# A change to a kernel

A Trainium2 kernel in raw Bass. Each change is traced through the code before it is run; then its result is given, and at the end why.

## The inputs

From the reference program:

~~~python
kernel_name = 'mk_xattn_ffn_d1_seqx_r2_c08a36'
~~~

The reference program's inputs, by name, type and shape:

~~~text
x: float32 [8, 512, 512]
ctx_1024: float32 [8, 120, 512]
mask_BxS2_ik0: int32 [8, 120]
L0_xattn_Wq: float32 [512, 512]
L0_xattn_bq: float32 [512]
L0_xattn_Wk: float32 [512, 512]
L0_xattn_bk: float32 [512]
L0_xattn_Wv: float32 [512, 512]
L0_xattn_bv: float32 [512]
L0_xattn_Wo: float32 [512, 512]
L0_xattn_bo: float32 [512]
L0_ffn_w_gate: float32 [2048, 512]
L0_ffn_w_up: float32 [2048, 512]
L0_ffn_w_down: float32 [512, 2048]
~~~

## The kernel

This version passes the check below. Parts that the changes do not touch are left out, as marked.

~~~python
from contextlib import ExitStack
import numpy as np
import concourse.bass as bass
from concourse import mybir
F32 = mybir.dt.float32
F32R = mybir.dt.float32r
F16 = mybir.dt.float16
BF16 = mybir.dt.bfloat16
I32 = mybir.dt.int32
ALU = mybir.AluOpType
ACT = mybir.ActivationFunctionType
AX_X = mybir.AxisListType.X
P = 128
B, S, D = 8, 512, 512
SK = 120
H, DH = 16, 32
F = 2048
KC = D // P
TT = S // P
HG = 4
G = H // HG
NS = B * G
FU = F // 512
UNITS = 3 * FU
CHUNKS = 2 * UNITS
# ... lines 26 to 71 left out
def build(nc, x, ctx_t, mask_row, mask_col, wq, wk, wv, wo, bq, bk, bv, bo, w_all, out):
    with ExitStack() as stack:
# ... lines 74 to 88 left out
        wq_hi = sb("wq_hi", [P, G, KC, P], F32R)
        wq_lo = sb("wq_lo", [P, G, KC, P], F32R)
        wk_sb = sb("wk_sb", [P, G, KC, P])
        wv_sb = sb("wv_sb", [P, G, KC, P])
        xn_hi = [sb("xn_hi0", [P, KC, S], F32R)]
        xn_lo = [sb("xn_lo0", [P, KC, S], F32R)]
        assert cursor[0] - region_w == UNITS * 4096
        w_tern, _ = place("w_tern", [P, UNITS, KC, 512], BF16, region_w)
# ... lines 97 to 115 left out
        ctx_k = sb("ctx_k", [P, 2, KC, P])
# ... lines 117 to 125 left out
        mask_in_rows, at = place("mask_in_rows", [P, B, P], I32, region_a)
        mask_in_cols, at = place("mask_in_cols", [P, B], I32, at)
        assert at <= region_a + half_a
        wq_sb, _ = place("wq_sb", [P, G, KC * P], F32, region_a + half_a)
        wo_sb, _ = place("wo_sb", [P, KC, D], F32, region_a + 3 * half_a)
# ... lines 131 to 144 left out
        drop = sb("drop", [P, B, P])
        keep = sb("keep", [P, P])
        keep_key = sb("keep_key", [P, B])
        keep_head = sb("keep_head", [P, B, DH])
        kept = sb("kept", [P, B])
        none_kept = sb("none_kept", [P, B])
        per_kept = sb("per_kept", [P, B])
# ... lines 152 to 162 left out
        ident = sb("ident", [P, P])
        ident16 = sb("ident16", [P, P], F16)
        ones = sb("ones", [P, P])
# ... lines 166 to 172 left out
        bv_sb = sb("bv_sb", [P, D])
# ... lines 174 to 185 left out
        w_sums = sb("w_sums", [P, CHUNKS])
        w_mean = sb("w_mean", [P, 3])
# ... lines 188 to 195 left out
        bank = [stack.enter_context(nc.psum_tensor(f"bank{i}", [P, 512], F32)) for i in range(8)]
        SC, PJ, OX, PV, DEN = bank[0:4], bank[4], bank[5], bank[6], bank[7]
        GB, UB, YB = bank[0:2], bank[2:4], bank[6:8]
        x1_d = nc.dram_tensor("x1_d", [NS, P, D], F32)
        w_d = nc.dram_tensor("w_d", [UNITS, P, KC * 512], BF16)
        def sem(name):
            return stack.enter_context(nc.semaphore(name))
        mask_in, bias_in, bv_in, bo_in = sem("mask_in"), sem("bias_in"), sem("bv_in"), sem("bo_in")
# ... lines 204 to 208 left out
        ctx_loaded = [sem(f"ctx_loaded{k}") for k in range(2)]
# ... lines 210 to 215 left out
        w_tern_in = [sem(f"w_tern_in{u}") for u in range(UNITS)]
        xq_b_in = [sem(f"xq_b_in{k}") for k in range(4)]
# ... lines 218 to 224 stand in the diff
        wq_hi_out, xn_hi_out, q_hi_out, k_hi_out = sem("wq_hi_out"), sem("xn_hi_out"), sem("q_hi_out"), sem("k_hi_out")
        probs_out, z_out, zr_out, xq_out = sem("probs_out"), sem("z_out"), sem("zr_out"), sem("xq_out")
        w_round, w_t_out, w_abs_out = sem("w_round"), sem("w_t_out"), sem("w_abs_out")
        gate_out, hid_rounded, hid_cast = sem("gate_out"), sem("hid_rounded"), sem("hid_cast")
        ln1_step, xn_first = sem("ln1_step"), sem("xn_first")
        wq_lo_out, xn_lo_out, q_lo_out, k_lo_out = sem("wq_lo_out"), sem("xn_lo_out"), sem("q_lo_out"), sem("k_lo_out")
# ... lines 231 to 237 stand in the diff
        setup_dve, pick_out, w_step = sem("setup_dve"), sem("pick_out"), sem("w_step")
        last_turned = sem("last_turned")
# ... lines 240 to 248 left out
        def _(sp):
            x_tiles = x.rearrange("b (j p) d -> (b j) p d", p=P)
            out_tiles = out.rearrange("b (j p) d -> (b j) p d", p=P)
            def load_x(n):
                if n >= 4:
                    sp.wait_ge(xt_done, n - 3)
# ... lines 255 to 261 stand in the diff
                    sp.wait_ge(x1_out, t - 3)
                sp.dma_start(x_res[:, t % 4, :], x_tiles[t]).then_inc(res_loaded[t % 4], 16)
# ... lines 264 to 267 left out
            def load_raw(n):
                if n < 2:
                    sp.wait_ge(w_abs_out, CHUNKS)
# ... lines 271 to 310 left out
            def load_wk(m):
                sp.dma_start(wk_sb[:, m], wk[m]).then_inc(wk_in[m], 16)
            def load_wv(m):
                sp.dma_start(wv_sb[:, m], wv[m]).then_inc(wv_in[m], 16)
            for n in range(4):
# ... lines 316 to 330 stand in the diff
            load_wk(2)
            load_wv(2)
            load_x(6)
            load_ctx(1)
# ... lines 335 to 337 left out
            load_wv(3)
            for n in range(4):
                load_abs(n)
            def slot(s):
# ... lines 342 to 345 left out
                if s == 0:
                    sp.dma_start(bo_sb[:], bo.unsqueeze(0).broadcast_to([P, D])).then_inc(bo_in, 16)
                    sp.dma_start(wo_sb[:], wo.rearrange("(c p) n -> p c n", p=P)).then_inc(wo_in, 16)
                if 3 <= s < NS:
# ... lines 350 to 357 stand in the diff
                if 0 <= s - 7 < CHUNKS:
                    load_raw(s - 7)
                if 0 <= s - 9 < CHUNKS:
                    store_tern(s - 9)
                if s == 27:
                    sp.wait_ge(q_proj, NS - G)
# ... lines 364 to 370 stand in the diff
                    sp.wait_ge(xt_done, NS)
                    for k in range(4):
                        sp.wait_ge(x1_stored[k], 16)
                    for k in range(4):
                        load_norm(Lin(k), k)
                if s == 31:
                    turn_xq(Lin(0), 0, 0)
                    sp.wait_ge(q_proj, NS)
# ... lines 379 to 383 left out
            store_tern(CHUNKS - 1)
# ... lines 385 to 434 left out
        def _(pool):
            def rstd1_of(n):
                c = slice(n % 4, n % 4 + 1)
                pool.wait_ge(ln1_step, n * 2 + 2)
                nc.gpsimd.tensor_tensor(ve1[:, c], mv1[:, n % 4, 1:2], consts[:, 4:5], ALU.add).then_inc(rstd1_step, 1)
                pool.wait_ge(rstd1_step, n * 2 + 1)
                nc.gpsimd.tensor_tensor(rstd1[:, c], ve1[:, c], consts[:, 0:1], ALU.pow).then_inc(rstd1_step, 1)
            def norm1_apply(n):
                c = n % 4
                pool.wait_ge(rstd1_step, n * 2 + 2)
                nc.gpsimd.tensor_scalar(x_in[:, c, :], x_in[:, c, :], mv1[:, c, 0:1], rstd1[:, c:c + 1],
                                        ALU.subtract, ALU.mult).then_inc(xn_out, 1)
            def residual(t):
# ... lines 448 to 451 left out
                nc.gpsimd.tensor_tensor(x_res[:, four, :], x_res[:, four, :], bo_sb[:], ALU.add).then_inc(res_out, 1)
# ... lines 453 to 461 left out
                nc.gpsimd.tensor_tensor(att_lo[:, b % 2, m, :], rden[:], att_hi[:, b % 2, m, :].bitcast(F32),
                                        ALU.subtract).then_inc(att_lo_out, 1)
# ... lines 464 to 481 stand in the diff
                                        ALU.mult, ALU.add).then_inc(bv_out, 1)
            def spread_max(s):
# ... lines 484 to 488 left out
                nc.gpsimd.tensor_tensor(spread[:], mm[:].unsqueeze(1).broadcast_to([P, 16, 32]),
                                        near[:].unsqueeze(2).broadcast_to([P, 16, 32]), ALU.mult).then_inc(spread_out, 1)
            def norm2_root(t, four):
                c = slice(four, four + 1)
                pool.wait_ge(ln2_step, count(t * 2 + 2))
                nc.gpsimd.tensor_tensor(ve2[:, c], mv2[:, four, 1:2], consts[:, 4:5], ALU.add).then_inc(rstd2_step, 1)
# ... lines 495 to 502 left out
            def steps_of(t, four):
# ... lines 504 to 506 left out
                nc.gpsimd.tensor_tensor(s_gu[:, four, :], xs[:, four:four + 1].broadcast_to([P, 2]),
                                        w_mean[:, 0:2], ALU.mult).then_inc(s_gu_out, 1)
            nc.gpsimd.memset(ident[:], 0.0).then_inc(setup_pool, 1)
            nc.gpsimd.memset(ones[:], 1.0).then_inc(setup_pool, 1)
# ... lines 511 to 513 left out
            nc.gpsimd.affine_select(out=ident[:], in_=ident[:], compare_op=ALU.not_equal, fill=1.0, base=0,
                                    pattern=[[-1, P]], channel_multiplier=1).then_inc(setup_pool, 1)
            pool.wait_ge(setup_pool, 9)
            nc.gpsimd.tensor_copy(ident16[:], ident[:]).then_inc(setup_pool, 1)
            nc.gpsimd.memset(w_sums[:], 0.0).then_inc(setup_pool, 1)
            assert IDENT_DONE + 2 == POOL_SETUP
            rstd1_of(0)
            rstd1_of(1)
            pool.wait_ge(bias_in, 32)
            nc.gpsimd.tensor_scalar(bq_sb[:], bq_sb[:], DH ** -0.5, 0.0, ALU.mult, ALU.add).then_inc(setup_pool, 1)
            rstd1_of(2)
# ... lines 525 to 544 stand in the diff
                    residual(28)
                if s >= 28:
                    norm2_root(Lin(s - 28), s - 28)
# ... lines 548 to 556 stand in the diff
                slot(s)
            low_att(NS - 1)
# ... lines 559 to 570 left out
        def _(pe):
            def turn_x(n, where):
                if n < 4:
                    pe.wait_ge(xn_first, n + 1)
                else:
                    pe.wait_ge(xn_out, n - 3)
# ... lines 577 to 596 stand in the diff
                    pe.wait_ge(wq_lo_out, m + 1)
                if s == 0:
# ... lines 599 to 611 stand in the diff
                pe.wait_ge(k_lo_out, s + 1)
                for k, (k_part, q_part) in enumerate(((k_hi, q_hi), (k_hi, q_lo), (k_lo, q_hi))):
                    for hl in range(HG):
                        rows = slice(hl * DH, (hl + 1) * DH)
                        if k == 0 and s > 0:
                            pe.wait_ge(probs_out, (s - 1) * HG + hl + 1)
                        mm_ = nc.tensor.matmul(SC[hl][:], k_part[rows, four, :], q_part[rows, :], start=(k == 0),
                                               stop=(k == 2), tile_position=(hl * DH, 0))
                mm_.then_inc(scores, 1)
            def turn_max(s):
                pe.wait_ge(part_out, (s + 1) * (HG + 1))
                if s >= 2:
# ... lines 624 to 629 stand in the diff
                pe.wait_ge(spread_out, s + 1)
                for hl in range(HG):
                    rows = slice(hl * DH, (hl + 1) * DH)
                    nc.tensor.matmul(SC[hl][:], pick[rows, :], spread[rows].rearrange("p j t -> p (j t)"),
                                     start=False, stop=True, skip_group_check=True,
                                     tile_position=(hl * DH, 0)).then_inc(max_taken, 1)
            def value_product(s):
                four = s % 4
                pe.wait_ge(v_out, s + 1)
# ... lines 639 to 644 stand in the diff
                pe.wait_ge(m_out, min(s + 2, NS))
                for hl in range(HG):
                    mm_ = nc.tensor.matmul(DEN[hl * DH:(hl + 1) * DH, :], keep_head[0:SK, s // G, :],
                                           probs[0:SK, hl, :], start=True, stop=True, tile_position=(0, hl * DH))
                mm_.then_inc(pv_done, 1)
            O_PARTS = tuple((a, w, m) for a, w in ((att_hi, wo_hi), (att_hi, wo_lo), (att_lo, wo_hi)) for m in range(G))
            def project_o(t, where, first=0, last=len(O_PARTS)):
                b, j = t // TT, t % TT
                for k in range(first, last):
                    a_part, w_part, m = O_PARTS[k]
# ... lines 655 to 660 left out
                    mm_ = nc.tensor.matmul(where[:], a_part[:, b % 2, m, j * P:(j + 1) * P], w_part[:, m, :],
# ... lines 662 to 715 stand in the diff
                if u == 0:
# ... lines 717 to 724 left out
                for c in range(KC):
                    nc.tensor.matmul(gates[:], xq_b[:, four, c, :], w_tern[:, unit_place(u), c, :],
                                     start=(c == 0), stop=(c == KC - 1))
                    mm_ = nc.tensor.matmul(ups[:], xq_b[:, four, c, :], w_tern[:, unit_place(FU + u), c, :],
                                           start=(c == 0), stop=(c == KC - 1))
                mm_.then_inc(gu_done, 1)
            def down(t, quarter, four, two):
# ... lines 732 to 739 left out
                for c in range(KC):
                    mm_ = nc.tensor.matmul(YB[two][:], hid_t[:, four, quarter * KC + c, :],
# ... lines 742 to 745 left out
            def turn_last(half, where):
                pe.wait_ge(last_rounded[half], 1)
                halves = hid[:, (NS - 1) % 2, :].bitcast(F16)
                for c in range(8):
                    col = (half * 8 + c) * P
                    mm_ = nc.tensor.transpose(where[:, c * 64:(c + 1) * 64].bitcast(F16),
# ... lines 752 to 786 left out
            for u in range(FU):
                down(Lin(NS - 1), u, (NS - 1) % 4, (NS - 1) % 2)
        @block.scalar
        def _(act):
            def sum_abs(n):
                act.wait_ge(w_abs_in[n % 4], (n // 4) * 16 + 16)
                nc.scalar.activation(w_abs[:, n % 4, :], w_abs[:, n % 4, :], ACT.Abs,
                                     accum_out=w_sums[:, n:n + 1]).then_inc(w_abs_out, 1)
            def turned_x(n, where):
                b, j = n // TT, n % TT
                act.wait_ge(xt_done, n + 1)
                if b >= 2:
                    act.wait_ge(q_proj, (b - 1) * G)
# ... lines 800 to 806 stand in the diff
                    .then_inc(k_hi_out, 1)
            def projected_q(s, where):
                act.wait_ge(q_proj, s + 1)
                if s > 0:
                    act.wait_ge(scores, s)
                nc.scalar.activation(q_hi[:], where[:], ACT.Identity, bias=bq_sb[:, s % G:s % G + 1])\
                    .then_inc(q_hi_out, 1)
            def high_wo(m):
                act.wait_ge(wo_in, 16)
                nc.scalar.activation(wo_hi[:, m, :], wo_sb[:, m, :], ACT.Identity).then_inc(wo_hi_out, 1)
            def high_att(s):
                b, m = s // G, s % G
                act.wait_ge(den_step, s * 4 + 4)
# ... lines 820 to 840 left out
            def ternary(n):
                two = n % 2
                if n == 0:
                    act.wait_ge(w_step, 3)
                act.wait_ge(w_raw_in[two], (n // 2) * 16 + 16)
                which = n // (CHUNKS // 3)
# ... lines 847 to 853 left out
            def high_wq(m):
                act.wait_ge(wq_in[m], 16)
                nc.scalar.activation(wq_hi[:, m].rearrange("p c n -> p (c n)"), wq_sb[:, m, :], ACT.Identity,
# ... lines 857 to 895 stand in the diff
                if 4 * s < CHUNKS:
                    sum_abs(4 * s + 3)
            def silu(t, u, four, where=None):
# ... lines 899 to 903 left out
                nc.scalar.activation(gate[:, u % 2, :], (where or GB[u % 2])[:], ACT.Silu, scale=s_gu[:, four, 0:1])\
# ... lines 905 to 957 left out
        def _(dve):
            def norm1(n):
                c = n % 4
                dve.wait_ge(x_loaded[c], 16 * (n // 4 + 1))
                if n >= 8:
                    dve.wait_ge(xn_out, n - 7)
                nc.vector.bn_stats(stat1[:, c, :], x_in[:, c, :]).then_inc(ln1_step, 1)
                dve.wait_ge(ln1_step, n * 2 + 1)
                nc.vector.bn_aggr(mv1[:, c, :], stat1[:, c, :]).then_inc(ln1_step, 1)
            def norm1_apply(n):
                c = n % 4
                dve.wait_ge(rstd1_step, n * 2 + 2)
                nc.vector.tensor_scalar(x_in[:, c, :], x_in[:, c, :], mv1[:, c, 0:1], rstd1[:, c:c + 1],
                                        ALU.subtract, ALU.mult).then_inc(xn_first, 1)
            def split_x(n, where):
                b, j = n // TT, n % TT
                cols = slice(j * P, (j + 1) * P)
                dve.wait_ge(xn_hi_out, n + 1)
                nc.vector.tensor_tensor(xn_lo[b % 2][:, :, cols], where[:].rearrange("p (c t) -> p c t", c=KC),
                                        xn_hi[b % 2][:, :, cols].bitcast(F32), ALU.subtract).then_inc(xn_lo_out, 1)
            def split_q(s, where):
                dve.wait_ge(q_hi_out, s + 1)
                nc.vector.scalar_tensor_tensor(out=q_lo[:], in0=where[:], scalar=bq_sb[:, s % G:s % G + 1],
                                               in1=q_hi[:].bitcast(F32), op0=ALU.add, op1=ALU.subtract)\
                    .then_inc(q_lo_out, 1)
            def split_k(s, where):
                dve.wait_ge(k_hi_out, s + 1)
                nc.vector.scalar_tensor_tensor(out=k_lo[:, s % 4, :], in0=where[:, 0:P],
                                               scalar=bk_sb[:, s % G:s % G + 1],
                                               in1=k_hi[:, s % 4, :].bitcast(F32), op0=ALU.add, op1=ALU.subtract)\
# ... lines 988 to 993 stand in the diff
                dve.wait_ge(bv_out, b + 1)
# ... lines 995 to 1011 stand in the diff
                    dve.wait_ge(max_turned, s)
                for hl in range(HG):
                    nc.vector.tensor_reduce(part[:, hl, 0, :],
                                            SC[hl][:].rearrange("p (j r) -> p j r", r=32), AX_X, ALU.max,
                                            apply_transpose=True).then_inc(part_out, 1)
                dve.wait_ge(part_out, s * (HG + 1) + HG)
                nc.vector.tensor_copy(part[:, :, 1, :], part[:, :, 0, :]).then_inc(part_out, 1)
            def split_max(s):
                dve.wait_ge(max_turned, s + 1)
                nc.vector.tensor_reduce(m_all[:], DEN[:, 0:P].rearrange("p (q t) -> p t q", t=32),
                                        AX_X, ALU.max).then_inc(m_out, 1)
                dve.wait_ge(m_out, s + 1)
                nc.vector.tensor_copy(m_hi[:], m_all[:]).then_inc(m_hi_out, 1)
                dve.wait_ge(m_hi_out, s + 1)
                if s > 0:
                    dve.wait_ge(spread_out, s)
                nc.vector.scalar_tensor_tensor(out=mm[:], in0=m_all[:], scalar=is_low[:], in1=m_hi[:].bitcast(F32),
                                               op0=ALU.mult, op1=ALU.subtract).then_inc(m_lo_out, 1)
            def attention_out(s):
# ... lines 1031 to 1042 left out
            def first_sum(t, where):
                dve.wait_ge(o_proj, t + 1)
                dve.wait_ge(res_out, t + 1)
                if t >= 2:
                    dve.wait_ge(x1_stored[(t - 2) % 4], ((t - 2) // 4) * 16 + 16)
                nc.vector.tensor_tensor(x1[:, t % 2, :], where[:], x_res[:, t % 4, :], ALU.add).then_inc(x1_out, 1)
            def norm2(t, four):
                dve.wait_ge(xl_in[four], count(((t - four) // 4) * 16 + 16))
                if t > 3:
                    dve.wait_ge(z_out, count(t - 3))
                nc.vector.bn_stats(stat2[:, four, :], xl[:, four, :]).then_inc(ln2_step, 1)
            def norm2_aggregate(four):
                nc.vector.bn_aggr(mv2[:, four, :], stat2[:, four, :]).then_inc(ln2_step, 1)
            def step_of(t, four, two):
# ... lines 1057 to 1068 left out
            def low_wq(m):
                dve.wait_ge(wq_hi_out, m + 1)
                nc.vector.scalar_tensor_tensor(out=wq_lo[:, m].rearrange("p c n -> p (c n)"), in0=wq_sb[:, m, :],
                                               scalar=DH ** -0.5,
                                               in1=wq_hi[:, m].rearrange("p c n -> p (c n)").bitcast(F32),
                                               op0=ALU.mult, op1=ALU.subtract).then_inc(wq_lo_out, 1)
# ... lines 1075 to 1077 left out
            nc.vector.tensor_reduce(low_half[:], ident[:].rearrange("p (h j) -> p h j", h=HG)[:, :, 16:32], AX_X, ALU.add)\
                .then_inc(setup_dve, 1)
            dve.wait_ge(setup_dve, 2)
            nc.vector.tensor_reduce(is_low[:], low_half[:], AX_X, ALU.add).then_inc(setup_dve, 1)
            dve.wait_ge(setup_dve, 3)
            nc.vector.tensor_scalar(sign[:], is_low[:], -2.0, 1.0, ALU.mult, ALU.add).then_inc(setup_dve, 1)
            dve.wait_ge(setup_dve, 4)
            nc.vector.tensor_copy(pick[:], sign[:].broadcast_to([P, P])).then_inc(pick_out, 1)
            norm1(0)
            norm1(1)
            norm1_apply(0)
            norm1(2)
            norm1_apply(1)
            norm1(3)
# ... lines 1092 to 1169 stand in the diff
                if u == 0:
                    if (t - 1) * 2 > 0:
                        dve.wait_ge(hid_cast, count((t - 1) * 2))
                cols = slice(u * 512, (u + 1) * 512)
                nc.vector.tensor_tensor(hid[:, two, cols], (where or UB[u % 2])[:], gate[:, u % 2, :], ALU.mult)\
                    .then_inc(hid_out, 1)
                dve.wait_ge(hid_out, count(t * FU + u + 1))
                nc.vector.tensor_reduce(hmax4[:, two, u:u + 1], hid[:, two, cols], AX_X, ALU.max,
                                        apply_absolute_value=True).then_inc(hid_max, 1)
            def hidden_scale(t, four, two):
                c = slice(two, two + 1)
                dve.wait_ge(hid_max, count(t * FU + FU))
                nc.vector.tensor_reduce(hmax[:, c], hmax4[:, two, :], AX_X, ALU.max).then_inc(h_step, 1)
                dve.wait_ge(h_step, count(t * 5 + 1))
                nc.vector.tensor_scalar(hcl[:, c], hmax[:, c], s_gu[:, four, 1:2], Q_EPS, ALU.mult, ALU.max)\
# ... lines 1185 to 1270 left out
~~~

## The check

Each version is built for the chip and then run in the instruction-level simulator with its race detector on. The run must end, and the outputs must be finite and agree with the reference within bounds. A version can fail by a data race, a semaphore race, a deadlock, NaN or inf, wrong values, a read of memory that it has not written, or a refusal by the build. The simulator fills memory that was never written with NaN and refuses most reads of bytes that still belong to an earlier tile.

## Change 1, to the kernel above

~~~diff
--- before.py
+++ after.py
@@ -218,7 +218,7 @@
         x1_b_in = [sem(f"x1_b_in{k}") for k in range(4)]
         hid_t_in = [[sem(f"hid_t_in{k}{half}") for half in range(2)] for k in range(4)]
         y_stored = [sem(f"y_stored{k}") for k in range(2)]
-        xt_done, q_proj, kv_proj = sem("xt_done"), sem("q_proj"), sem("kv_proj")
+        xt_done, q_proj, k_proj, v_proj = sem("xt_done"), sem("q_proj"), sem("k_proj"), sem("v_proj")
         scores, max_turned, max_taken = sem("scores"), sem("max_turned"), sem("max_taken")
         pv_done, o_proj, w_sum = sem("pv_done"), sem("o_proj"), sem("w_sum")
         gu_done, y_done = sem("gu_done"), sem("y_done")
@@ -231,7 +231,8 @@
         v_out, part_out, m_out, m_hi_out, m_lo_out = (
             sem("v_out"), sem("part_out"), sem("m_out"), sem("m_hi_out"), sem("m_lo_out"))
         den_step, x1_out, ln2_step, z_step = sem("den_step"), sem("x1_out"), sem("ln2_step"), sem("z_step")
-        drop_out, keep_step, masked_out, bv_out = sem("drop_out"), sem("keep_step"), sem("masked_out"), sem("bv_out")
+        rest_in, cols_in, head_out, counted = sem("rest_in"), sem("cols_in"), sem("head_out"), sem("counted")
+        drop_out, key_step, masked_out, bv_out = sem("drop_out"), sem("key_step"), sem("masked_out"), sem("bv_out")
         mean_step, ctx_out, kept_out = sem("mean_step"), sem("ctx_out"), sem("kept_out")
         wo_hi_out, wo_lo_out, att_hi_out, att_lo_out = (
             sem("wo_hi_out"), sem("wo_lo_out"), sem("att_hi_out"), sem("att_lo_out"))
@@ -255,7 +256,7 @@
                 sp.dma_start(x_in[:, n % 4, :], x_tiles[n]).then_inc(x_loaded[n % 4], 16)
             def load_ctx(b):
                 if b >= 2:
-                    sp.wait_ge(kv_proj, (b - 1) * G)
+                    sp.wait_ge(v_proj, (b - 1) * G)
                 sp.dma_start(ctx_sb[:, b % 2], ctx_t[b]).then_inc(ctx_loaded[b % 2], 16)
             def load_res(t):
                 if t >= 4:
@@ -316,15 +317,15 @@
                 load_x(n)
             load_wq(0)
             load_ctx(0)
+            sp.dma_start(mask_in_rows[:, 0, :], mask_row[:, 0:P].broadcast_to([P, P])).then_inc(mask_in, 16)
+            load_wv(0)
+            load_wv(1)
+            sp.dma_start(bv_sb[0:SK, :], bv.unsqueeze(0).broadcast_to([SK, D])).then_inc(bv_in, 16)
             load_wk(0)
-            sp.dma_start(mask_in_rows[:].rearrange("p b n -> p (b n)"), mask_row.broadcast_to([P, B * P]))\
-                .then_inc(mask_in, 16)
-            sp.dma_start(mask_in_cols[:], mask_col).then_inc(mask_in, 16)
-            load_wv(0)
-            sp.dma_start(bv_sb[0:SK, :], bv.unsqueeze(0).broadcast_to([SK, D])).then_inc(bv_in, 16)
             load_wk(1)
-            load_wv(1)
             load_wq(1)
+            sp.dma_start(mask_in_rows[:, 1:B, :].rearrange("p b n -> p (b n)"),
+                         mask_row[:, P:B * P].broadcast_to([P, (B - 1) * P])).then_inc(rest_in, 16)
             load_x(4)
             load_x(5)
             load_wq(2)
@@ -350,8 +351,8 @@
                     load_res(s - 3)
                 if s >= 30:
                     load_res(s - 1)
-                if s % G == 0 and 2 <= s // G + 1 < B:
-                    load_ctx(s // G + 1)
+                if s % G == 2 and s // G + 2 < B:
+                    load_ctx(s // G + 2)
                 if 4 * s + 4 < CHUNKS:
                     for n in range(4 * s + 4, 4 * s + 8):
                         load_abs(n)
@@ -364,7 +365,7 @@
                     for u in (0, FU, 1, FU + 1):
                         load_tern(u)
                 if s == 30:
-                    sp.wait_ge(kv_proj, NS)
+                    sp.wait_ge(v_proj, NS)
                     for u in (2, FU + 2, 3, FU + 3):
                         load_tern(u)
                 if s == 27:
@@ -464,18 +465,18 @@
             def mask_ctx(b):
                 if b > 0:
                     pool.wait_ge(masked_out, b * 2)
-                pool.wait_ge(drop_out, 1)
+                pool.wait_ge(drop_out, 1 if b == 0 else 2)
                 nc.gpsimd.tensor_scalar(keep[:], drop[:, b, :], -1.0, 1.0, ALU.mult, ALU.add).then_inc(masked_out, 1)
                 pool.wait_ge(masked_out, b * 2 + 1)
                 pool.wait_ge(ctx_loaded[b % 2], 16 * (b // 2 + 1))
                 if b >= 2:
-                    pool.wait_ge(kv_proj, (b - 1) * G)
+                    pool.wait_ge(v_proj, (b - 1) * G)
                 nc.gpsimd.tensor_tensor(ctx_k[:, b % 2], ctx_sb[:, b % 2], keep[:].unsqueeze(1).broadcast_to([P, KC, P]),
                                         ALU.mult).then_inc(masked_out, 1)
             def mask_bias(b):
                 if b == 0:
                     pool.wait_ge(bv_in, 16)
-                    pool.wait_ge(keep_step, 5)
+                    pool.wait_ge(key_step, 2)
                 else:
                     pool.wait_ge(v_out, b * G)
                 nc.gpsimd.tensor_scalar(bv_kept[0:SK, :], bv_sb[0:SK, :], keep_key[0:SK, b:b + 1], 0.0,
@@ -525,20 +526,25 @@
             rstd1_of(3)
             mask_ctx(0)
             mask_bias(0)
-            for n in (4, 5, 6):
-                rstd1_of(n)
-                norm1_apply(n)
+            rstd1_of(4)
+            norm1_apply(4)
             def slot(s):
                 spread_max(s)
+                if s == 0:
+                    rstd1_of(5)
+                    norm1_apply(5)
+                    mask_ctx(1)
+                if s == 5:
+                    rstd1_of(11)
+                    norm1_apply(11)
                 if 1 <= s < 5:
                     low_wo(s - 1)
                 if 4 <= s < 31:
                     residual(s - 4)
-                b = s // G + 1
-                if s % G == 1 and b < B:
-                    mask_ctx(b)
-                if s % G == 2 and b < B:
-                    mask_bias(b)
+                if s % G == 3 and (s + 5) // G < B:
+                    mask_ctx((s + 5) // G)
+                if s % G == 2 and s // G + 1 < B:
+                    mask_bias(s // G + 1)
                 if s == 30:
                     residual(27)
                 if s == 31:
@@ -548,9 +554,12 @@
                     if s >= 29:
                         steps_of(Lin(s - 29), s - 29)
                     norm2_apply(s - 28, s % 2)
+                if s < 5:
+                    rstd1_of(s + 6)
+                    norm1_apply(s + 6)
                 if s > 0:
                     low_att(s - 1)
-                if s + 7 < NS:
+                if 5 <= s < NS - 7:
                     rstd1_of(s + 7)
                     norm1_apply(s + 7)
             for s in range(NS):
@@ -577,20 +586,25 @@
                 for c in range(KC):
                     mm_ = nc.tensor.transpose(where[:, c * P:(c + 1) * P], x_in[:, n % 4, c * P:(c + 1) * P], ident[:])
                 mm_.then_inc(xt_done, 1)
-            def project_kv(s, where):
+            def project_k(s, where):
                 b, m = s // G, s % G
                 pe.wait_ge(ctx_out, (b + 1) * KC)
                 if s < G:
                     pe.wait_ge(wk_in[m], 16)
+                for c in range(KC):
+                    mm_ = nc.tensor.matmul(where[:, 0:P], wk_sb[:, m, c, :], ctx_k[:, b % 2, c, :],
+                                           start=(c == 0), stop=(c == KC - 1))
+                mm_.then_inc(k_proj, 1)
+            def project_v(s, where):
+                b, m = s // G, s % G
+                pe.wait_ge(ctx_loaded[b % 2], 16 * (b // 2 + 1))
+                if s < G:
                     pe.wait_ge(wv_in[m], 16)
-                for c in range(KC):
-                    nc.tensor.matmul(where[:, 0:P], wk_sb[:, m, c, :], ctx_k[:, b % 2, c, :],
-                                     start=(c == 0), stop=(c == KC - 1))
                 for c in range(KC):
                     mm_ = nc.tensor.matmul(where[0:SK, 256:256 + P], ctx_sb[:, b % 2, c, 0:SK],
                                            wv_sb[:, m, c, :], start=(c == 0), stop=(c == KC - 1))
-                mm_.then_inc(kv_proj, 1)
-            def project_q(s, where):
+                mm_.then_inc(v_proj, 1)
+            def project_q(s, where, first=0, last=3):
                 b, m = s // G, s % G
                 if s < G:
                     pe.wait_ge(wq_hi_out, m + 1)
@@ -599,13 +613,16 @@
                     pe.wait_ge(xn_hi_out, TT)
                 else:
                     pe.wait_ge(xn_lo_out, b * TT + TT)
-                for k, (w_part, x_part) in enumerate(((wq_hi, xn_hi), (wq_lo, xn_hi), (wq_hi, xn_lo))):
+                parts = ((wq_hi, xn_hi), (wq_lo, xn_hi), (wq_hi, xn_lo))
+                for k in range(first, last):
+                    w_part, x_part = parts[k]
                     if s == 0 and k == 2:
                         pe.wait_ge(xn_lo_out, TT)
                     for c in range(KC):
                         mm_ = nc.tensor.matmul(where[:], w_part[:, m, c, :], x_part[b % 2][:, c, :],
                                                start=(k == 0 and c == 0), stop=(k == 2 and c == KC - 1))
-                mm_.then_inc(q_proj, 1)
+                if last == 3:
+                    mm_.then_inc(q_proj, 1)
             def head_scores(s):
                 b, four = s // G, s % 4
                 pe.wait_ge(q_lo_out, s + 1)
@@ -624,6 +641,8 @@
                     pe.wait_ge(den_step, (s - 2) * 4 + 1)
                 elif s == 0:
                     pe.wait_ge(q_lo_out, 1)
+                if s == 8:
+                    pe.wait_ge(w_step, 1)
                 nc.tensor.transpose(DEN[:, 0:P], part[:].rearrange("p h r j -> p (h r j)"), ident[:])\
                     .then_inc(max_turned, 1)
             def take_max(s):
@@ -639,6 +658,8 @@
                 pe.wait_ge(probs_out, s * HG + HG)
                 if s > 0:
                     pe.wait_ge(den_step, s * 4)
+                elif s == 0:
+                    pe.wait_ge(xn_lo_out, 6)
                 for hl in range(HG):
                     nc.tensor.matmul(PV[hl * DH:(hl + 1) * DH, :], v_sb[0:SK, four, hl * DH:(hl + 1) * DH],
                                      probs[0:SK, hl, :], start=True, stop=True, tile_position=(0, hl * DH))
@@ -662,54 +683,86 @@
                                            start=(k == 0), stop=(k == len(O_PARTS) - 1))
                 if last == len(O_PARTS):
                     mm_.then_inc(o_proj, 1)
+            def keep_busy(times):
+                for _ in range(times):
+                    nc.tensor.matmul(PV[:, 0:P], ident[:], ident[:], start=True, stop=True)
             pe.wait_ge(setup_pool, IDENT_DONE)
+            keep_busy(10)
             for n in range(4):
                 turn_x(n, SC[n])
+                keep_busy(2)
+            pe.wait_ge(key_step, 1)
+            nc.tensor.matmul(PJ[:, 0:B], ones[0:SK, :], keep_key[0:SK, :], start=True, stop=True)\
+                .then_inc(counted, 1)
             project_q(0, DEN)
-            project_kv(0, OX)
-            project_kv(1, PV)
-            turn_x(4, PJ)
+            project_v(0, OX)
+            project_v(1, PV)
+            project_k(0, OX)
+            project_k(1, PV)
             pe.wait_ge(setup_pool, POOL_SETUP)
-            pe.wait_ge(keep_step, 6)
             pe.wait_ge(pick_out, 1)
+            def first_slot():
+                head_scores(0)
+                pe.wait_ge(v_out, 1)
+                project_q(1, OX)
+                turn_x(4, PJ)
+                turn_max(0)
+                take_max(0)
+                pe.wait_ge(xn_lo_out, 5)
+                project_k(2, PJ)
+                project_v(2, PJ)
+            def early_slot(s):
+                head_scores(s)
+                if s == 1:
+                    pe.wait_ge(v_out, 2)
+                    turn_x(5, PV)
+                pe.wait_ge(q_lo_out, s + 1)
+                project_q(s + 1, OX)
+                pe.wait_ge(v_out, s + 2)
+                turn_x(s + 5, PJ)
+                turn_max(s)
+                if s == 1:
+                    pe.wait_ge(head_out, 1)
+                value_product(s - 1)
+                take_max(s)
+                pe.wait_ge(xn_lo_out, s + 6)
+                project_k(s + 2, PJ)
+                project_v(s + 2, PJ)
             def slot(s):
+                t = s - 5 if s < 31 else 27
                 head_scores(s)
+                if s + 5 < NS:
+                    if s == 5:
+                        pe.wait_ge(v_out, s + 2)
+                    turn_x(s + 5, PJ)
+                pe.wait_ge(v_out, min(s + 2, NS))
+                if s == 31:
+                    pe.wait_ge(x1_out, 27)
+                project_o(t, OX)
+                turn_max(s)
+                value_product(s - 1)
+                if s + 5 < NS:
+                    pe.wait_ge(xn_lo_out, s + 6)
+                if s < NS - 1:
+                    project_q(s + 1, PJ, 0, 1)
+                take_max(s)
+                if s < NS - 1:
+                    project_q(s + 1, PJ, 1, 3)
                 if s == 7:
                     pe.wait_ge(w_abs_out, CHUNKS)
-                    nc.tensor.matmul(PJ[:, 0:CHUNKS], ones[:], w_sums[:], start=True, stop=True).then_inc(w_sum, 1)
-                    pe.wait_ge(w_step, 1)
-                if s + 5 < NS:
-                    if s == 0:
-                        pe.wait_ge(xn_lo_out, 5)
-                    elif s <= 5:
-                        pe.wait_ge(v_out, s + 2)
-                    turn_x(s + 5, PJ)
-                if s < 5:
-                    pe.wait_ge(v_out, s + 1)
-                    project_q(s + 1, OX)
-                if s >= 5:
-                    pe.wait_ge(v_out, min(s + 2, NS))
-                    if s == 31:
-                        pe.wait_ge(x1_out, 27)
-                    project_o(s - 5 if s < 31 else 27, OX, 0, 10)
-                turn_max(s)
-                if s >= 5:
-                    project_o(s - 5 if s < 31 else 27, OX, 10)
-                if s > 0:
-                    value_product(s - 1)
-                take_max(s)
-                if s + 5 < NS:
-                    pe.wait_ge(xn_lo_out, s + 6)
-                if 5 <= s < NS - 1:
-                    project_q(s + 1, PJ)
+                    pe.wait_ge(den_step, (s - 1) * 4 + 1)
+                    nc.tensor.matmul(DEN[:, 0:CHUNKS], ones[:], w_sums[:], start=True, stop=True).then_inc(w_sum, 1)
                 if s + 2 < NS:
-                    if s >= 5:
-                        pe.wait_ge(x1_out, s - 4)
-                    project_kv(s + 2, OX if s >= 5 else PJ)
+                    pe.wait_ge(x1_out, s - 4)
+                    project_k(s + 2, OX)
+                    project_v(s + 2, OX)
                 if s == 30:
                     pe.wait_ge(x1_out, 26)
                     project_o(26, OX)
-            for s in range(NS):
+            first_slot()
+            for s in range(1, 5):
+                early_slot(s)
+            for s in range(5, NS):
                 slot(s)
             def gate_up(t, u, four, pair=None):
                 gates, ups = pair or (GB[u % 2], UB[u % 2])
@@ -800,7 +853,7 @@
                 nc.scalar.activation(xn_hi[b % 2][:, :, j * P:(j + 1) * P],
                                      where[:].rearrange("p (c t) -> p c t", c=KC), ACT.Identity).then_inc(xn_hi_out, 1)
             def projected_k(s, where):
-                act.wait_ge(kv_proj, s + 1)
+                act.wait_ge(k_proj, s + 1)
                 if s >= 4:
                     act.wait_ge(scores, s - 3)
                 nc.scalar.activation(k_hi[:, s % 4, :], where[:, 0:P], ACT.Identity, bias=bk_sb[:, s % G:s % G + 1])\
@@ -857,39 +910,49 @@
                                      scale=DH ** -0.5).then_inc(wq_hi_out, 1)
             nc.scalar.dma_start(bq_sb[:], bq).then_inc(bias_in, 16)
             nc.scalar.dma_start(bk_sb[:], bk).then_inc(bias_in, 16)
+            nc.scalar.dma_start(mask_in_cols[:], mask_col).then_inc(cols_in, 16)
             turned_x(0, SC[0])
             high_wq(0)
             for n in range(1, 4):
                 turned_x(n, SC[n])
-            high_wq(1)
             act.wait_ge(setup_pool, POOL_SETUP)
             projected_q(0, DEN)
+            high_wq(1)
             projected_k(0, OX)
             projected_k(1, PV)
-            turned_x(4, PJ)
             high_wq(2)
             high_wq(3)
             def slot(s):
-                if s + 5 < NS:
+                if s >= 5 and s + 5 < NS:
                     turned_x(s + 5, PJ)
+                if s == 1:
+                    turned_x(5, PV)
                 if 4 * s < CHUNKS:
                     sum_abs(4 * s)
                     sum_abs(4 * s + 1)
                 if s < 5:
                     projected_q(s + 1, OX)
-                if 4 * s < CHUNKS:
+                if s == 0:
+                    turned_x(4, PJ)
+                elif s < 5:
+                    turned_x(s + 5, PJ)
+                if 4 * s < CHUNKS and s > 0:
                     sum_abs(4 * s + 2)
                 if 0 <= s - 8 < CHUNKS:
                     ternary(s - 8)
                 exponentials(s)
                 if 5 <= s < NS - 1:
                     projected_q(s + 1, PJ)
+                if s < 5:
+                    projected_k(s + 2, PJ)
                 if s > 0:
                     high_att(s - 1)
-                if 1 <= s < 5:
-                    high_wo(s - 1)
-                if s + 2 < NS:
-                    projected_k(s + 2, OX if s >= 5 else PJ)
+                if s < 4:
+                    high_wo(s)
+                if s == 0:
+                    sum_abs(2)
+                if 5 <= s < NS - 2:
+                    projected_k(s + 2, OX)
                 if s >= 29:
                     rounded(Lin(s - 29), s - 29, (s - 29) % 2)
                     cast_xq(Lin(s - 29), s - 29, (s - 29) % 2)
@@ -988,6 +1051,7 @@
                     .then_inc(k_lo_out, 1)
             def value_bias(s, where):
                 m = s % G
+                dve.wait_ge(v_proj, s + 1)
                 if s >= 4:
                     dve.wait_ge(pv_done, s - 3)
                 b = s // G
@@ -995,17 +1059,29 @@
                 nc.vector.scalar_tensor_tensor(out=v_sb[0:SK, s % 4, :], in0=where[0:SK, 256:256 + P],
                                                scalar=keep_key[0:SK, b:b + 1], in1=bv_kept[0:SK, m * P:(m + 1) * P],
                                                op0=ALU.mult, op1=ALU.add).then_inc(v_out, 1)
-            def mean_ctx(b):
+            def sum_ctx(b):
                 dve.wait_ge(masked_out, b * 2 + 2)
+                if b > 0:
+                    dve.wait_ge(ctx_out, b * KC)
                 nc.vector.tensor_reduce(ctx_sum[:], ctx_k[:, b % 2, :, 0:SK], AX_X, ALU.add).then_inc(mean_step, 1)
                 dve.wait_ge(mean_step, b * 2 + 1)
                 nc.vector.tensor_scalar(ctx_mean[:], ctx_sum[:], per_kept[:, b:b + 1], 0.0, ALU.mult, ALU.add)\
                     .then_inc(mean_step, 1)
+            def join_mean(b, first, last):
                 dve.wait_ge(mean_step, b * 2 + 2)
-                for c in range(KC):
+                for c in range(first, last):
                     nc.vector.scalar_tensor_tensor(out=ctx_k[:, b % 2, c, :], in0=drop[:, b, :], scalar=ctx_mean[:, c:c + 1],
                                                    in1=ctx_k[:, b % 2, c, :], op0=ALU.mult, op1=ALU.add)\
                         .then_inc(ctx_out, 1)
+            def count_keys():
+                dve.wait_ge(counted, 1)
+                nc.vector.tensor_scalar(none_kept[:], PJ[:, 0:B], 0.0, 1.0, ALU.is_equal, ALU.mult)\
+                    .then_inc(kept_out, 1)
+                nc.vector.tensor_scalar(kept[:], PJ[:, 0:B], 1.0, 1.0, ALU.max, ALU.mult).then_inc(kept_out, 1)
+                dve.wait_ge(kept_out, 1)
+                nc.vector.tensor_tensor(keep_key[:], keep_key[:], none_kept[:], ALU.max).then_inc(key_step, 1)
+                dve.wait_ge(kept_out, 2)
+                nc.vector.reciprocal(per_kept[:], kept[:]).then_inc(kept_out, 1)
             def maxima(s):
                 dve.wait_ge(scores, s + 1)
                 if s > 0:
@@ -1092,78 +1168,94 @@
             norm1_apply(2)
             low_wq(0)
             norm1_apply(3)
+            dve.wait_ge(cols_in, 16)
+            nc.vector.tensor_scalar(keep_key[:], mask_in_cols[:], 0.0, 1.0, ALU.not_equal, ALU.mult).then_inc(key_step, 1)
+            dve.wait_ge(mask_in, 16)
+            nc.vector.tensor_scalar(drop[:, 0, :], mask_in_rows[:, 0, :], 0.0, 1.0, ALU.is_equal, ALU.mult)\
+                .then_inc(drop_out, 1)
             for n in range(4):
                 split_x(n, SC[n])
-            dve.wait_ge(mask_in, 32)
-            nc.vector.tensor_scalar(drop[:], mask_in_rows[:], 0.0, 1.0, ALU.is_equal, ALU.mult).then_inc(drop_out, 1)
-            dve.wait_ge(drop_out, 1)
-            nc.vector.tensor_reduce(kept[:], drop[:, :, 0:SK], AX_X, ALU.add).then_inc(keep_step, 1)
-            nc.vector.tensor_scalar(keep_key[:], mask_in_cols[:], 0.0, 1.0, ALU.not_equal, ALU.mult).then_inc(keep_step, 1)
-            dve.wait_ge(keep_step, 1)
-            nc.vector.tensor_scalar(none_kept[:], kept[:], float(SK), 1.0, ALU.is_equal, ALU.mult).then_inc(keep_step, 1)
-            nc.vector.tensor_scalar(kept[:], kept[:], -1.0, float(SK), ALU.mult, ALU.add).then_inc(keep_step, 1)
-            dve.wait_ge(keep_step, 4)
-            nc.vector.tensor_tensor(keep_key[:], keep_key[:], none_kept[:], ALU.max).then_inc(keep_step, 1)
-            nc.vector.tensor_tensor(kept[:], kept[:], none_kept[:], ALU.max).then_inc(kept_out, 1)
-            dve.wait_ge(kept_out, 1)
-            nc.vector.reciprocal(per_kept[:], kept[:]).then_inc(kept_out, 1)
-            dve.wait_ge(kept_out, 2)
-            mean_ctx(0)
-            dve.wait_ge(keep_step, 5)
-            nc.vector.tensor_copy(keep_head[:], keep_key[:].unsqueeze(2).broadcast_to([P, B, DH])).then_inc(keep_step, 1)
-            norm1(4)
-            low_wq(1)
+            count_keys()
+            dve.wait_ge(kept_out, 3)
+            sum_ctx(0)
+            join_mean(0, 0, KC)
             dve.wait_ge(setup_pool, POOL_SETUP)
             split_q(0, DEN)
+            norm1(4)
             split_k(0, OX)
             value_bias(0, OX)
-            norm1(5)
+            low_wq(1)
             split_k(1, PV)
             value_bias(1, PV)
-            split_x(4, PJ)
-            norm1(6)
+            def first_slot():
+                maxima(0)
+                split_max(0)
+                norm1(5)
+                split_x(4, PJ)
+                split_q(1, OX)
+                dve.wait_ge(rest_in, 16)
+                nc.vector.tensor_scalar(drop[:, 1:B, :], mask_in_rows[:, 1:B, :], 0.0, 1.0, ALU.is_equal, ALU.mult)\
+                    .then_inc(drop_out, 1)
+                low_wq(2)
+                norm1(6)
+                nc.vector.tensor_copy(keep_head[:], keep_key[:].unsqueeze(2).broadcast_to([P, B, DH])).then_inc(head_out, 1)
+                split_k(2, PJ)
+                value_bias(2, PJ)
             def slot(s):
                 if s == 31:
                     first_sum(26, OX)
                 maxima(s)
+                if s == 1:
+                    split_x(5, PV)
+                if s >= 5 and s + 5 < NS:
+                    split_x(s + 5, PJ)
+                split_max(s)
+                if s < 5:
+                    split_x(s + 5, PJ)
+                    split_q(s + 1, OX)
+                if s == 1:
+                    low_wq(3)
+                if s == 5:
+                    norm1(11)
+                if s >= 5:
+                    first_sum(s - 5 if s < 31 else 27, OX)
+                b = s // G + 1
+                if s == 1 or (s % G == 0 and b < B):
+                    sum_ctx(b)
+                if s % G == 1 and b < B:
+                    if b == 1:
+                        dve.wait_ge(mean_step, 4)
+                    join_mean(b, 0, 2)
+                if s % G == 2 and b < B:
+                    join_mean(b, 2, KC)
+                attention_out(s - 1)
+                if s >= 28:
+                    norm2(Lin(s - 28), s - 28)
+                    dve.wait_ge(ln2_step, (s - 28) * 2 + 1)
+                    norm2_aggregate(s - 28)
+                if s >= 29:
+                    step_of(Lin(s - 29), s - 29, (s - 29) % 2)
+                if s < 5:
+                    norm1(s + 6)
+                elif s + 7 < NS:
+                    norm1(s + 7)
+                if 5 <= s < NS - 1:
+                    split_q(s + 1, PJ)
                 if s == 7:
                     dve.wait_ge(w_sum, 1)
-                    nc.vector.tensor_reduce(w_mean[:], PJ[:, 0:CHUNKS].rearrange("p (w n) -> p w n", w=3),
+                    nc.vector.tensor_reduce(w_mean[:], DEN[:, 0:CHUNKS].rearrange("p (w n) -> p w n", w=3),
                                             AX_X, ALU.add).then_inc(w_step, 1)
                     dve.wait_ge(w_step, 1)
                     nc.vector.tensor_scalar(w_mean[:], w_mean[:], 1.0 / (F * D), Q_EPS, ALU.mult, ALU.max)\
                         .then_inc(w_step, 1)
                     dve.wait_ge(w_step, 2)
                     nc.vector.reciprocal(w_scale[:], w_mean[:]).then_inc(w_step, 1)
-                if s + 5 < NS:
-                    split_x(s + 5, PJ)
-                split_max(s)
-                if s < 5:
-                    split_q(s + 1, OX)
-                if s == 0:
-                    low_wq(2)
-                    low_wq(3)
-                if s >= 5:
-                    first_sum(s - 5 if s < 31 else 27, OX)
-                if s > 0:
-                    attention_out(s - 1)
-                if s >= 28:
-                    norm2(Lin(s - 28), s - 28)
-                    dve.wait_ge(ln2_step, (s - 28) * 2 + 1)
-                    norm2_aggregate(s - 28)
-                if s >= 29:
-                    step_of(Lin(s - 29), s - 29, (s - 29) % 2)
-                if s + 7 < NS:
-                    norm1(s + 7)
-                if 5 <= s < NS - 1:
-                    split_q(s + 1, PJ)
                 if s + 2 < NS:
                     where = OX if s >= 5 else PJ
                     split_k(s + 2, where)
                     value_bias(s + 2, where)
-                if s % G == 1 and s // G + 1 < B:
-                    mean_ctx(s // G + 1)
-            for s in range(NS):
+            first_slot()
+            for s in range(1, NS):
                 slot(s)
             def hidden(t, u, two, where=None):
                 dve.wait_ge(gate_out, count(t * FU + u + 1))
~~~

### Trace

1. Hunks in order.
- Semaphores: `kv_proj` becomes `k_proj`, `v_proj`. `keep_step` becomes `key_step`; `rest_in`, `cols_in`, `head_out`, `counted` are new.
- SP: ctx reloads wait on `v_proj`. Mask row 0 loads first, rows 1 to 7 on `rest_in`. `load_ctx` moves to `s % G == 2`. The w_tern wait uses `v_proj`.
- Pool: `drop_out` 1 or 2, `v_proj` in `mask_ctx`, `key_step` 2 in `mask_bias`, and a new order of norms 4 to 11 and masks.
- PE: `project_kv` split, `project_q` divisible, `keep_busy` on PV, key count in PJ, `first_slot`/`early_slot`/`slot`, and w_sums moved from PJ to DEN.
- ACT: `projected_k` waits on `k_proj`; mask columns load on its queue; slots reordered.
- DVE: `value_bias` waits on `v_proj`. `mean_ctx` becomes `sum_ctx`/`join_mean`. `count_keys` is added, and w_mean reads DEN.

2. Key count. DVE writes keep_key (`key_step` 1). PE waits for 1 and multiplies `ones[0:SK]` by `keep_key[0:SK]` into PJ[:, 0:8], then `counted` 1. DVE waits, makes none_kept = (count == 0) and kept = max(count, 1), and only then rewrites keep_key (`key_step` 2). The matmul has finished reading by then. The values equal the old SK − dropped formula, provided the row and column masks agree. per_kept is `kept_out` 3, waited for before `sum_ctx(0)`. PJ is next written by `turn_x(4, PJ)`, after PE waits `v_out` 1, which follows count_keys on DVE. Closed.

3. Does DVE read keep_head's source safely? The old `keep_step` 5 wait is gone. `value_bias(0)` waits `bv_out` 1, Pool produced that after `key_step` 2, and the copy follows on DVE. PE reads keep_head in `value_product(0)` after `head_out` 1. Ordered.

4. Mask rows. drop[:, 0] is written after `mask_in` 16. drop[:, 1:8] is written after `rest_in` 16 as `drop_out` 2. `mask_ctx(1)` waits for 2, and `join_mean(1)` follows through `masked_out` 4. What overlays mask_in_rows at region_a stands in omitted lines, so no finding rests there.

5. Startup and slot 0. `keep_busy` reads ident after IDENT_DONE and writes PV[:, 0:P], which nobody reads before `project_k(1, PV)` overwrites it. PE goes on to project_q(0), v(0), v(1), k(0), k(1). Pool runs rstd 4 after mask_bias(0), while DVE reaches norm1(4) after split_q(0), which needs q_proj 1. Slot 0 on DVE is maxima, split_max, norm1(5), split_x(4), split_q(1), drop, low_wq(2), norm1(6), the keep_head copy, split_k(2), value_bias(2). Pool takes spread, 5, mask_ctx(1), 6. ACT takes projected_q(1), turned_x(4), exponentials(0), projected_k(2). PE supplies these in the same order. No cycle.

6. Slot 1. `turn_x(5, PV)` waits `v_out` 2, so both readers of PV are finished. `value_product(0)` waits `xn_lo_out` 6 before overwriting PV. `turn_x(6, PJ)` waits `v_out` 3, covering value_bias(2, PJ). project_q(2, OX) waits `q_lo_out` 2. Each reuse of a bank waits for its last reader.

7. Contexts. At SP slot 2, load_ctx(2) waits `v_proj` 4, reached in PE slot 1. Pool slot 3 runs mask_ctx(2), DVE slot 4 sum_ctx(2), and slots 5 and 6 the joins, giving `ctx_out` 12. project_k(8) at PE slot 6 needs 12. The last is mask_ctx(7) in slot 23. For b=1, sum and half the join run in slot 1, the rest in slot 2, before k(4). `v_proj` 4 also implies K products 0 to 3, because PE issues each K before its V from product 2 on. The ctx_k rewrite is covered.

8. Norms. Pool slot 4 applies 10, giving xn_out 7, and PE slot 5 turn_x(10) needs 7. Slot 5 handles 11 and 12 on both Pool and DVE. norm1(12) waits xn_out 5. The counts meet.

9. w_sums in DEN. At s=7 PE waits `den_step` 25; DVE gets there in attention_out(6), before its `w_sum` wait. That this step is the last reader of DEN is in omitted lines, though `turn_max` relies on the same step. Slot 8's turn_max waits `w_step` 1. The split `project_q(s+1, PJ, 0, 1)` and `(…, 1, 3)` keeps start only at k=0 and stop at k=2, and take_max between them uses the SC banks. Closed.

10. The split K and V signals. In `first_slot`, PE issues `project_k(2, PJ)`, whose last matmul increments `k_proj` to 3, and immediately `project_v(2, PJ)`, four more matmuls into PJ[0:SK, 256:384]. Does the ACT read of K wait for V? `projected_k(2, PJ)` waits only `act.wait_ge(k_proj, s + 1)`, i.e. 3, and reads PJ[:, 0:128]. The preceding exponentials(0) depends on the earlier take_max, and says nothing of V. So a TensorE write and a ScalarE read may run in the same bank and the same quadrants.

11. Do different columns excuse it? The Trainium skill's PSUM page says any two engines on one bank × 32-partition quadrant at once collide, disjoint columns included. DVE has the same exposure: `split_k` waits `k_hi_out`, which descends from `k_proj` alone, and reads where[:, 0:P]. Only the later `value_bias` has `dve.wait_ge(v_proj, s + 1)`.

12. How often? At startup V comes before K in OX and PV, so `k_proj` 1 and 2 cover both; there it is safe. From s=2 in PJ, and at s=5 in `project_k(s + 2, OX)` then `project_v(s + 2, OX)`, up to product 31, the order is K then V. The old `kv_proj`, raised after V, closed this; the removed wait has no replacement. At product 31 the same pair, k_proj 32 before v_proj 32, is open.

13. Weighing. No deadlock or wrong count was found; data columns are disjoint, so byte values would agree in a model blind to banks. The first fault is the unordered PE write and ACT read of bank PJ at product 2, repeated in OX. The doubt is whether the detector judges by bank or by bytes. Forecast: a PSUM bank conflict reported as a data race.

Verdict before the run: it fails with a data race (chance of passing: 42 in 100).

### Result

The version failed with a data race.

~~~text
PsumBankConflict: PSUM bank conflict (core 0): Activation READ(bank4) and the earlier PE WRITE(bank4) both use PSUM bank 4, partitions 0-31, and nothing orders them: the earlier instruction is PE instruction #104 and engine Activation is only synchronized with PE instructions through #100.
Prior Instruction I-1737 :  PE Matmult out=[dt.float32@bank4_set+256:[[512, 120], [1, 128]]] in=[dt.float32@wv_sb_52_set+1408:[[2048, 128], [1, 128]], dt.float32@ctx_sb_70_set+384:[[1024, 128], [1, 120]]] start_tensor_calc=False stop_tensor_calc=True tile_size=(128, 128) tile_position=(0, 0)  update:S[v_proj]++1
Current Instruction I-5170 : ACT Activation wait:S[k_proj]>=3 out=[dt.float32r@k_hi_67_set+256:[[512, 128], [1, 128]]] in=[dt.float32@bank4_set:[[512, 128], [1, 128]], dt.float32@bk_sb_118_set+2:[[4, 128], [1, 1]], 1, 0] func=ActivationFunctionType.Identity  update:S[k_hi_out]++1
~~~

## Trying a fix

Step 10 already holds this fault: the printed ACT read waits S[k_proj]>=3, while the prior PE Matmult into bank4+256 updates S[v_proj], so it is the value product 2. A `v_proj` wait in `projected_k` also covers the `OX` uses and `split_k`, which follows `k_hi_out`.

~~~diff
--- before.py
+++ after.py
@@ -855,4 +855,5 @@
             def projected_k(s, where):
                 act.wait_ge(k_proj, s + 1)
+                act.wait_ge(v_proj, s + 1)
                 if s >= 4:
                     act.wait_ge(scores, s - 3)
~~~

ACT now reads K only after both products have left the bank, at startup too, and `split_k` inherits that order. PE issues `project_v` right after `project_k` and needs only loads that ACT does not hold back, so no cycle is expected. The K-before-V order that `mask_ctx` relies on stays. The remaining risk is a hidden second fault, such as the later mask rows meeting a likely overlay of `region_a` in left-out lines. Chance of passing: 66 in 100.

The patched version passed the check.

The simulator run confirms that the added wait removes the reported conflict and leads to no deadlock or other failure there; the patched version was not run on a chip. The patch cures the fault. It gives up the overlap of the K reads, ACT's and through `k_hi_out` the DVE's, with the V matmuls of the same product, and that overlap is the fault itself. The waits on `v_proj` elsewhere stay. The printed code has no other wait on `k_proj`, which from product 2 on is now covered by the `v_proj` wait beside it. In the try, "left the bank" should read that PE has finished writing both products there. Its remark on loads needs a limit: SP does wait for ACT, as in `sp.wait_ge(w_abs_out, CHUNKS)`, ahead of later context loads, but those counts come from earlier ACT work than the K reads that need these loads. The `region_a` overlay in the forecast is a guess at left-out lines, marked there as likely.

## Why change 1 failed

The Trainium skill's PSUM page decides the case: two engines may not use one bank × 32-partition quadrant at once, even at disjoint columns. It measures such pairs on trn2 as `PSUM_COLLISION` with mostly wrong reads, so a chip is exposed whenever the accesses overlap. This kernel's own chip behaviour was not run. Before the change, `kv_proj` was incremented only after the last V matmul, so ACT's one wait covered both products.

The trace in hindsight. The forecast was right, and steps 10 to 12 decided it. The doubt in step 13, bank or bytes, is settled: the detector reports a bank conflict although K reads columns from 0 and V writes from 256. Step 11's DVE exposure was not named by the message; the same added wait closes it through `k_hi_out`. The pass of the patched version agrees with the closings in steps 2 to 9 for the simulator only. Step 4 left the overlay of `mask_in_rows` open, and step 9 took the last reader of DEN from left-out lines.

To carry over. When one completion semaphore is split in two for matmul groups that share a PSUM bank, check that every ScalarE or VectorE access of the bank is ordered, before or after, against each matmul that writes the same bank and 32-partition quadrant, whatever columns that matmul writes.
